# A change to a kernel

A Trainium2 kernel in Tile for eight cores. Each change is traced through the code before it is run; then its result is given, and at the end why.

## The reference

~~~python
import numpy as np
import jax
import jax.numpy as jnp
def _softmax(x, axis=-1):
    return jax.nn.softmax(x, axis=axis)
def _gelu(x):
    return jax.nn.gelu(x, approximate=True)
def _silu(x):
    return jax.nn.silu(x)
def _sigmoid(x):
    return jax.nn.sigmoid(x)
def _layernorm(x, axis=-1, eps=1e-05):
    m = jnp.mean(x, axis=axis, keepdims=True)
    v = jnp.var(x, axis=axis, keepdims=True)
    return (x - m) / jnp.sqrt(v + eps)
def _scatter_add(tgt, idx, src, axis=0):
    return tgt.at[idx].add(src)
def _segment_sum(src, seg, n):
    return jax.ops.segment_sum(src, seg, n)
kernel_name = 'mk_seq_postln_d1_jaxref_r8_63142f'
def setup_float32(seed: int=0):
    np.random.seed(seed)
    _w = jnp.asarray
    def _L0_attn_setup():
        import jax, jax.numpy as jnp
        import numpy as np
        import math
        N_HEAD = 16
        N_EMBD = 128
        HEAD_D = N_EMBD // N_HEAD
        BASE = 1250
        def rope(Y):
            d = Y.shape[-1]
            t = Y.shape[-2]
            theta = BASE ** (-2.0 * jnp.arange(d // 2, dtype=Y.dtype) / d)
            theta2 = jnp.concatenate([theta, theta], axis=0)
            pos = jnp.arange(1, t + 1, dtype=Y.dtype)
            C = pos[:, None] * theta2[None, :]
            cos, sin = (jnp.cos(C), jnp.sin(C))
            Y2 = jnp.concatenate([-Y[..., d // 2:], Y[..., :d // 2]], axis=-1)
            return Y * cos + Y2 * sin
        key = jax.random.key(0)
        ks = jax.random.split(key, 9)
        s = 0.02
        x = jax.random.normal(ks[0], (4, 256, N_EMBD), dtype=jnp.float32)
        Wq = jax.random.normal(ks[1], (N_EMBD, N_EMBD), dtype=jnp.float32) * s
        bq = jnp.zeros((N_EMBD,), dtype=jnp.float32)
        Wk = jax.random.normal(ks[2], (N_EMBD, N_EMBD), dtype=jnp.float32) * s
        bk = jnp.zeros((N_EMBD,), dtype=jnp.float32)
        Wv = jax.random.normal(ks[3], (N_EMBD, N_EMBD), dtype=jnp.float32) * s
        bv = jnp.zeros((N_EMBD,), dtype=jnp.float32)
        Wo = jax.random.normal(ks[4], (N_EMBD, N_EMBD), dtype=jnp.float32) * s
        bo = jnp.zeros((N_EMBD,), dtype=jnp.float32)
        return {'x': x, 'Wq': Wq, 'bq': bq, 'Wk': Wk, 'bk': bk, 'Wv': Wv, 'bv': bv, 'Wo': Wo, 'bo': bo}
    _L0_attn_in = _L0_attn_setup()
    def _L0_ffn_setup():
        import jax, jax.numpy as jnp
        import numpy as np
        key = jax.random.key(0)
        k1, k2, k3 = jax.random.split(key, 3)
        B, S, D, E, H = (4, 256, 128, 8, 128)
        x = jax.random.normal(k1, (B, S, D), dtype=jnp.float32)
        Wg = jax.random.normal(k2, (D, E), dtype=jnp.float32) / np.sqrt(D)
        We = jax.random.normal(k3, (E, D, H), dtype=jnp.float32) / np.sqrt(D)
        be = jnp.zeros((E, H), dtype=jnp.float32)
        return {'x': x, 'Wg': Wg, 'We': We, 'be': be}
    _L0_ffn_in = _L0_ffn_setup()
    _d = {'L0_attn_x': _L0_attn_in['x'], 'L0_attn_Wq': _L0_attn_in['Wq'], 'L0_attn_bq': _L0_attn_in['bq'], 'L0_attn_Wk': _L0_attn_in['Wk'], 'L0_attn_bk': _L0_attn_in['bk'], 'L0_attn_Wv': _L0_attn_in['Wv'], 'L0_attn_bv': _L0_attn_in['bv'], 'L0_attn_Wo': _L0_attn_in['Wo'], 'L0_attn_bo': _L0_attn_in['bo'], 'L0_ffn_Wg': _L0_ffn_in['Wg'], 'L0_ffn_We': _L0_ffn_in['We'], 'L0_ffn_be': _L0_ffn_in['be']}
    _x0 = _d['L0_attn_x']
    _d['L0_attn_x'] = jax.random.normal(jax.random.fold_in(jax.random.key(0), 1), (16, 512, 128), dtype=_x0.dtype)
    del _x0
    return _d
def reference_float32(L0_attn_x, L0_attn_Wq, L0_attn_bq, L0_attn_Wk, L0_attn_bk, L0_attn_Wv, L0_attn_bv, L0_attn_Wo, L0_attn_bo, L0_ffn_Wg, L0_ffn_We, L0_ffn_be):
    def _L0_attn_ref(x, Wq, bq, Wk, bk, Wv, bv, Wo, bo):
        import jax, jax.numpy as jnp
        import numpy as np
        import math
        N_HEAD = 16
        N_EMBD = 128
        HEAD_D = N_EMBD // N_HEAD
        BASE = 1250
        def rope(Y):
            d = Y.shape[-1]
            t = Y.shape[-2]
            theta = BASE ** (-2.0 * jnp.arange(d // 2, dtype=Y.dtype) / d)
            theta2 = jnp.concatenate([theta, theta], axis=0)
            pos = jnp.arange(1, t + 1, dtype=Y.dtype)
            C = pos[:, None] * theta2[None, :]
            cos, sin = (jnp.cos(C), jnp.sin(C))
            Y2 = jnp.concatenate([-Y[..., d // 2:], Y[..., :d // 2]], axis=-1)
            return Y * cos + Y2 * sin
        b, t, _ = x.shape
        def split_heads(y):
            return y.reshape(b, t, N_HEAD, HEAD_D).transpose(0, 2, 1, 3)
        q = split_heads(x @ Wq.T + bq)
        k = split_heads(x @ Wk.T + bk)
        v = split_heads(x @ Wv.T + bv)
        q, k = (rope(q), rope(k))
        scale = math.sqrt(HEAD_D)
        att = jnp.einsum('bhqd,bhkd->bhqk', q, k) / scale
        mask = jnp.tril(jnp.ones((t, t), dtype=bool))
        att = jnp.where(mask, att, -jnp.inf)
        att = jax.nn.softmax(att, axis=-1)
        y = jnp.einsum('bhqk,bhkd->bhqd', att, v)
        y = y.transpose(0, 2, 1, 3).reshape(b, t, N_EMBD)
        return y @ Wo.T + bo
    def _L0_ffn_ref(x, Wg, We, be):
        import jax, jax.numpy as jnp
        import numpy as np
        B, S, D = x.shape
        E = Wg.shape[1]
        T = B * S
        xf = x.reshape(T, D)
        gates = jax.nn.softmax(xf @ Wg, axis=-1)
        top_g, top_i = jax.lax.top_k(gates, 2)
        top_g = top_g / jnp.sum(top_g, axis=-1, keepdims=True)
        tok = jnp.arange(T)
        dispatch = jnp.zeros((E, T), dtype=gates.dtype)
        for i in range(2):
            dispatch = dispatch.at[top_i[:, i], tok].add(top_g[:, i])
        y = jnp.einsum('td,edh->eth', xf, We) + be[:, None, :]
        out = jnp.einsum('et,eth->th', dispatch, y)
        return out.reshape(B, S, -1)
    x = L0_attn_x
    x = _layernorm(x + _L0_attn_ref(x, L0_attn_Wq, L0_attn_bq, L0_attn_Wk, L0_attn_bk, L0_attn_Wv, L0_attn_bv, L0_attn_Wo, L0_attn_bo), axis=-1)
    x = _layernorm(x + _L0_ffn_ref(x, L0_ffn_Wg, L0_ffn_We, L0_ffn_be), axis=-1)
    return x
_drawn_inputs = setup_float32
def setup_float32(seed=0):
    import zlib
    import numpy as np
    out = dict(_drawn_inputs(seed))
    spreads = {'L0_attn_bq': (0.0, 0.8),
     'L0_attn_bk': (0.0, 0.8),
     'L0_attn_bv': (0.0, 0.1),
     'L0_attn_bo': (0.0, 0.1),
     'L0_ffn_be': (0.0, 0.1)}
    factors = {'L0_attn_Wq': 8.0, 'L0_attn_Wk': 5.692}
    for name, (base, spread) in spreads.items():
        noise = np.random.default_rng([zlib.crc32(name.encode()), seed]).standard_normal(out[name].shape)
        drawn = base * np.exp(spread * noise) if base else spread * noise
        out[name] = jnp.asarray(drawn.astype(out[name].dtype))
    for name, factor in factors.items():
        out[name] = (out[name] * factor).astype(out[name].dtype)
    return out
def setup_inputs():
    return {k: jnp.asarray(v).astype(jnp.bfloat16) for k, v in setup_float32(0).items()}
def reference(**inputs):
    out = reference_float32(**{k: v.astype(jnp.float32) for k, v in inputs.items()})
    return jax.tree.map(lambda v: v.astype(jnp.bfloat16), out)
~~~

## The kernel

This version passes the check below. Parts that the changes do not touch are left out, as marked.

~~~python
import numpy as np
import ml_dtypes
from collections import deque
from contextlib import ExitStack
import concourse.bass as bass
from concourse import mybir
BF = mybir.dt.bfloat16
F32 = mybir.dt.float32
AF = mybir.ActivationFunctionType
OP = mybir.AluOpType
AX = mybir.AxisListType
ET = mybir.EngineType
bf16 = ml_dtypes.bfloat16
def input_shard_spec():
    return {"L0_attn_x": (("core_a", "core_b", "hbm"), None, None)}
def _consts():
    c = {}
    I = np.eye(128, dtype=np.float32)
    R = np.zeros((128, 128), np.float32)
    for h in range(16):
        for d in range(8):
            if d < 4:
                R[h * 8 + d + 4, h * 8 + d] = -1.0
            else:
                R[h * 8 + d - 4, h * 8 + d] = 1.0
    C = I - 1.0 / 128
    row0 = np.zeros((128, 128), np.float32)
    row0[0] = 1.0
    c["mats"] = np.concatenate([I, R], 1).astype(bf16)
    c["mats2"] = np.concatenate([C, np.zeros((128, 8)), np.full((128, 1), 1 / 128, np.float32), row0], 1).astype(bf16)
    theta = 1250.0 ** (-2.0 * np.arange(4) / 8)
    pos = np.arange(1, 513)
    ang = theta[:, None].astype(np.float32) * pos[None, :].astype(np.float32)
    cos = np.tile(np.cos(ang), (32, 1))
    sin = np.tile(np.sin(ang), (32, 1))
    s = 1 / np.sqrt(8.0)
    cs = np.stack([cos * s, sin * s, cos, sin], 1).astype(bf16)
    c["cs"] = np.stack([cs[:, :, :256], cs[:, :, 256:]], 0)
    km = np.zeros((128, 16), np.float32)
    for p in range(128):
        km[p, p // 8] = 1
    c["km"] = km
    return c
def kernel(tc, ins, outs):
    nc = tc.nc
    K = _consts()
    x, out = ins["L0_attn_x"], outs[0]
    d_mats = nc.inline_tensor(K["mats"], name="c_mats")
    d_mats2 = nc.inline_tensor(K["mats2"], name="c_mats2")
    d_cs = nc.inline_tensor(K["cs"], name="c_cs")
    d_km = nc.inline_tensor(K["km"], name="c_km")
    W = {k: ins["L0_attn_" + k] for k in ("Wq", "Wk", "Wv", "Wo", "bq", "bk", "bv", "bo")}
    with ExitStack() as es:
        cp = es.enter_context(tc.sbuf_pool(name="const", bufs=1))
        wk = es.enter_context(tc.sbuf_pool(name="work", bufs=5))
        sm = es.enter_context(tc.sbuf_pool(name="small", bufs=5))
        pp = es.enter_context(tc.sbuf_pool(name="ptiles", bufs=20))
        M_BUFS = {"m": 2, "l": 1, "s": 2}
        LO, HI = 1e-30, 1e30
        U = [(0, 0, (0, 1)), (0, 1, (0, 1)), (1, 0, (0, 1)), (1, 1, (0,)), (1, 1, (1,))]
        ps_s = es.enter_context(tc.psum_pool(name="ps_s", bufs=2))
        ps_o = es.enter_context(tc.psum_pool(name="ps_o", bufs=1))
        ps_m = es.enter_context(tc.psum_pool(name="ps_m", bufs=2))
        ps_l = es.enter_context(tc.psum_pool(name="ps_l", bufs=1))
        mats = cp.tile([128, 256], BF, name="mats")
        ident, rotm = mats[:, 0:128], mats[:, 128:256]
        M = cp.tile([128, 265], BF, name="M")
        cen, row0 = M[:, 0:128], M[:, 137:265]
        xsA = cp.tile([128, 4, 2, 128], BF, name="xsA")
        xs = [xsA[:, u] for u in range(4)]
        w_sb = {k: cp.tile([128, 128], BF, name="w" + k) for k in ("Wq", "Wk", "Wv", "Wo")}
        cs = [cp.tile([128, 4, 256], BF, name=f"cs{i}") for i in range(2)]
        km = cp.tile([128, 16], F32, name="km")
        we = cp.tile([128, 8, 128], BF, name="we")
        bcol = {k: cp.tile([128, 1], BF, name="c" + k) for k in ("bq", "bk", "bv", "bo")}
        beS = cp.tile([128, 2, 128], BF, name="beS")
        def ldx(eng, u):
            eng.dma_start(out=xs[u], in_=x[u // 2, (u % 2) * 256:(u % 2) * 256 + 256].rearrange("(t p) d -> p t d", p=128))
        def ldb(eng, k):
            eng.dma_start(out=bcol[k][:], in_=W[k].rearrange("(p o) -> p o", o=1))
        nc.sync.dma_start(out=mats[:], in_=d_mats[:, :])
        nc.scalar.dma_start(out=w_sb["Wq"][:], in_=W["Wq"][:, :])
        ldx(nc.sync, 0)
        nc.scalar.dma_start(out=w_sb["Wk"][:], in_=W["Wk"][:, :])
        ldb(nc.sync, "bq")
        ldb(nc.scalar, "bk")
        nc.scalar.preload_act_table_set("natural_log_exp_and_others")
        nc.sync.dma_start(out=cs[0][:], in_=d_cs[0])
        nc.sync.dma_start(out=km[:], in_=d_km[:, :])
        nc.sync.dma_start(out=w_sb["Wv"][:], in_=W["Wv"][:, :])
        ldx(nc.sync, 1)
        nc.sync.dma_start(out=cs[1][:], in_=d_cs[1])
# ... lines 93 to 95 left out
        nc.sync.dma_start(out=M[:, 128:136], in_=ins["L0_ffn_Wg"][:, :])
        nc.sync.dma_start(out=w_sb["Wo"][:], in_=W["Wo"][:, :])
        ldb(nc.sync, "bv")
        ldb(nc.sync, "bo")
        xall = cp.tile([128, 8, 1024], BF, name="xall")
        rsA = cp.tile([128, 8, 16], F32, name="rsA")
        fl = cp.tile([128, 8], F32, name="fl")
        flall = cp.tile([128, 8, 8], F32, name="flall")
        nc.gpsimd.memzero(fl[:])
        va = [cp.tile([128, 2, 16, 9], BF, name=f"va{u}") for u in range(4)]
        kM = [cp.tile([128, 16, 256], BF, name=f"kM{u}") for u in range(4)]
        epsc = cp.tile([128, 2], F32, name="epsc")
        onesm = cp.tile([128, 512], BF, name="onesm")
        nc.vector.memset(onesm[:], 1.0)
        nc.vector.memset(epsc[:, 0:1], 1e-5)
        nc.vector.memset(epsc[:, 1:2], 1e-10)
# ... lines 112 to 114 left out
        nc.gpsimd.memset(va[1][:], 1.0)
        nc.gpsimd.memset(va[3][:], 1.0)
        nc.gpsimd.dma_start(out=we[:], in_=ins["L0_ffn_We"].rearrange("e d h -> d e h"))
        nc.gpsimd.memzero(beS[:])
        for i in range(2):
            nc.gpsimd.dma_start(out=beS[8 * i:8 * i + 8, i, :], in_=ins["L0_ffn_be"][:, :])
        dr = es.enter_context(tc.tile_pool(name="dram", bufs=1, space=bass.MemoryType.DRAM))
        kc = dr.tile([128, 256], BF, name="kc")
        kd = dr.tile([128, 4096], BF, name="kd")
        kd_diag = bass.AP(kd[:].tensor, kd[:].offset, [[8 * 4096 + 256, 16], [4096, 8], [1, 256]])
        d_disp = [dr.tile([16, 128], BF, name=f"d_disp{i}") for i in range(3)]
        dispB = [cp.tile([128, 16, 128], BF, name=f"dispB{i}") for i in range(3)]
        dpad = [cp.tile([128, 128], BF, name=f"dpad{i}") for i in range(5)]
        for t in dpad:
            nc.gpsimd.memzero(t[:])
        brow = cp.tile([128, 138], BF, name="brow")
        nc.gpsimd.memzero(brow[:])
        wqT = cp.tile([128, 256], BF, name="wqT")
        wkT = cp.tile([128, 256], BF, name="wkT")
        wvT = cp.tile([128, 128], BF, name="wvT")
        woM = cp.tile([128, 138], BF, name="woM")
        brot = cp.tile([128, 2], F32, name="brot")
        bres = cp.tile([128, 1], F32, name="bres")
        csg = cp.tile([128, 8], F32, name="csg")
        xT = [cp.tile([128, 256], BF, name=f"xT{u}") for u in range(4)]
        qT = [cp.tile([128, 256], BF, name=f"qT{u}") for u in range(4)]
        oT = [cp.tile([128, 256], BF, name=f"oT{i}") for i in range(4)]
        res = [cp.tile([128, 2, 128], BF, name=f"res{i}") for i in range(4)]
        every = [cp.tile([128, 8, 256], BF, name=f"every{i}") for i in range(4)]
        def mk(u, heads, kb):
            b, H, qts = U[u]
            qs = [q for q in qts if 2 * H + q >= kb]
            w = 128 * len(qs)
            n = 1024 // w
            return [(u, [(h, kb, i * w, w) for i, h in enumerate(heads[g:g + n])]) for g in range(0, len(heads), n)]
        lo, hi = list(range(8)), list(range(8, 16))
        S = []
        for u, hd, kbs in ((0, lo, (0, 1)), (0, hi, (0, 1)), (1, lo, (0, 1)), (2, lo, (0, 1)), (2, hi, (0, 1)),
                           (1, hi, (0, 1)), (1, lo, (2, 3)), (1, hi, (2, 3)),
                           (3, lo, (2, 0, 1)), (3, hi, (2, 0, 1)), (4, lo, (3, 0, 1, 2)), (4, hi, (3, 0, 1, 2))):
            for kb in kbs:
                S += mk(u, hd, kb)
        clk = {"PE": 1.7, "ACT": 0.0, "DVE": 3.0, "SP": 0.0, "Pool": 0.0}
        exps = [0]
        def free_act():
            return exps[0] >= len(S) and clk["ACT"] + 0.4 < clk["DVE"] + 0.3
        m_live = {"m": [], "l": [], "s": []}
        late = []
        have = {('q', 0), ('k', 0)}
        def mt(shape, dt=F32, nm="m", tag="m"):
            if exps[0] >= len(S) and use_s(tag):
                tag = "s"
            lv = m_live[tag]
            n = M_BUFS[tag]
            assert len(lv) < n or not lv[-n]
            lv.append(True)
            if tag == "s":
                return (tag, len(lv) - 1), ps_s.tile(shape, dt, name=nm, tag="sc")
            return (tag, len(lv) - 1), (ps_m if tag == "m" else ps_l).tile(shape, dt, name=nm, tag=tag)
        m_time = {}
        def tag_time(tag, cnt=1):
            t = 0.0
            lv = m_live[tag]
            for i in range(cnt):
                j = len(lv) + i - M_BUFS[tag]
                if j >= 0:
                    if lv[j]:
                        return None
                    t = max(t, m_time.get((tag, j), 0.0))
            return t
        def use_s(tag):
            a, b = tag_time(tag), tag_time("s")
            return a is None or (b is not None and b < a)
        def mfree(ix):
            m_live[ix[0]][ix[1]] = False
        def wprep(k, dst, n, act, tag="m"):
            ix, p = mt([128, 512], tag=tag)
            nc.tensor.matmul(p[:, :n], w_sb[k][:], mats[:, :n], start=True, stop=True)
            if act:
                nc.scalar.copy(dst[:], p[:, :n])
            else:
                nc.vector.tensor_copy(out=dst[:], in_=p[:, :n])
            mfree(ix)
        def prep_late():
            yield "PE", 0.15, 1
            ix, p = mt([128, 512])
            nc.tensor.matmul(p[:, :137], w_sb["Wo"][:], M[:, :137], start=True, stop=True)
            nc.tensor.matmul(p[:, 256:264], onesm[:, :128], M[:, 128:136], start=True, stop=True)
            yield "DVE", 0.3, 0
            nc.vector.tensor_copy(out=woM[:, :137], in_=p[:, :137])
            nc.vector.tensor_copy(out=csg[:], in_=p[:, 256:264])
            mfree(ix)
            yield "PE", 0.25, 1
            ix, p = mt([128, 512])
            nc.tensor.matmul(p[:1, :137], bcol["bo"][:], M[:, :137], start=True, stop=False)
            nc.tensor.matmul(p[:1, :137], bcol["bv"][:], woM[:, :137], start=False, stop=True)
            nc.tensor.matmul(p[:, 256:257], cen, bcol["bo"][:], start=True, stop=False)
            nc.tensor.matmul(p[:, 256:257], woM[:, 0:128], bcol["bv"][:], start=False, stop=True)
            yield "DVE", 0.3, 0
            nc.vector.tensor_copy(out=brow[:1, :137], in_=p[:1, :137])
            nc.vector.tensor_copy(out=bres[:], in_=p[:, 256:257])
            mfree(ix)
            late.append(True)
        def xpose_pe(w):
            ix, p = mt([128, 2, 128], BF, "mt")
            for i in range(2):
                nc.tensor.transpose(p[:, i], xs[w][:, i], ident)
            return ix, p
        def xpose_dve(w, ixp):
            ix, p = ixp
            nc.vector.tensor_copy(out=xT[w][:], in_=p[:].rearrange("a b c -> a (b c)"))
            mfree(ix)
        def rope_mm(w, src):
            ix, p = mt([128, 2, 256])
            for r in range(2):
                nc.tensor.matmul(p[:, r], src[:, r * 128:(r + 1) * 128], xT[w][:], start=True, stop=True)
            return ix, p
        def rope_dve(w, ixp, dst, bk, bi, ci):
            ix, p = ixp
            t = wk.tile([128, 2, 256], BF, name="ropet")
            for r in range(2):
                bias = bcol[bk][:] if r == 0 else brot[:, bi:bi + 1]
                nc.vector.scalar_tensor_tensor(t[:, r], p[:, r], bias, cs[w % 2][:, ci + r], op0=OP.add, op1=OP.mult)
            nc.vector.tensor_add(dst, t[:, 0], t[:, 1])
            mfree(ix)
        kk = [cp.tile([128, 256], BF, name=f"kk{w}") for w in range(4)]
        def mask(w, h):
            nc.vector.tensor_scalar(kM[w][:, h], kk[w][:], km[:, h:h + 1], None, op0=OP.mult)
        def masks(w):
            if w == 3:
                clk["SP"] = max(clk["SP"], clk["DVE"]) + 5.5
                nc.sync.dma_start(out=kc[:], in_=kk[w][:])
                nc.sync.dma_start(out=kd_diag, in_=kc[:].rearrange("(h j) c -> h j c", j=8))
                nc.sync.dma_start(out=kM[w][:], in_=kd[:].rearrange("p (h c) -> p h c", c=256))
                return
            for h in range(16):
# ... lines 251 to 254 left out
                q = "Pool" if pool else "SP"
                clk[q] = max(clk[q], clk["DVE"]) + (0.5 if pool else 0.56)
                (nc.gpsimd if pool else nc.sync).dma_start(out=kM[w][8 * h:8 * h + 8, h], in_=kk[w][8 * h:8 * h + 8, :])
        def v_pe(w):
            ix, p = mt([128, 2, 128])
            for kb in range(2):
                nc.tensor.matmul(p[:, kb], xT[w][:, kb * 128:(kb + 1) * 128], wvT[:], start=True, stop=True)
            return ix, p
        def v_dve(w, ixp):
            ix, p = ixp
            nc.vector.tensor_copy(out=va[w][:, :, :, 0:8], in_=p[:].rearrange("p k (h d) -> p k h d", d=8))
            mfree(ix)
        def proj_x(w):
            yield "PE", 0.14, 1
            a = xpose_pe(w)
            yield "DVE", 0.2, 0
            xpose_dve(w, a)
        def proj_q(w):
            yield "PE", 0.27, 1
            pq = rope_mm(w, wqT)
            yield "DVE", 1.1, 0
            rope_dve(w, pq, qT[w][:], "bq", 0, 0)
            have.add(("q", w))
        def proj_k(w):
            yield "PE", 0.27, 1
            pk = rope_mm(w, wkT)
            yield "DVE", 1.1 + (0.8 if w == 2 else 0), 0
            rope_dve(w, pk, kk[w][:], "bk", 1, 2)
            masks(w)
            have.add(("k", w))
        def proj_v(w):
            yield "PE", 0.14, 1
            a = v_pe(w)
            yield "DVE", 0.33, 0
            v_dve(w, a)
        def proj(w):
            yield from proj_x(w)
            if w == 1:
                yield from proj_q(w)
            else:
                yield from proj_k(w)
                yield from proj_q(w)
                yield from proj_v(w)
        def proj_kv(w):
            yield from proj_k(w)
            yield from proj_v(w)
        def guard():
            mm = cp.tile([128, 2], F32, name="gmm")
            rsv = rsA[:].rearrange("p a h -> p (a h)")
            yield "DVE", 0.5, 0
            nc.vector.reduce_max(mm[:, 0:1], rsv, axis=AX.X)
            nc.vector.tensor_reduce(mm[:, 1:2], rsv, op=OP.min, axis=AX.X)
            nc.gpsimd.tensor_scalar(mm[:, 0:1], mm[:, 0:1], HI, None, op0=OP.is_le)
            nc.gpsimd.tensor_scalar(mm[:, 1:2], mm[:, 1:2], LO, None, op0=OP.is_ge)
            nc.gpsimd.tensor_tensor(fl[:, 0:1], mm[:, 0:1], mm[:, 1:2], op=OP.mult)
            with tc.collective(replica_groups=[list(range(8))], shared_outs=[flall[:]], sems=1) as cc:
                (recv,) = cc.sems
                inc = cc.remote_dma_broadcast_einops(flall[:], fl[:], remote_sem=recv, repeat="R p f -> S p R f")
                cc.wait_inc(recv, inc, acquire=[flall[:]])
            yield "DVE", 0.2, 0, True, clk["DVE"] + 6.5
            flm = cp.tile([128, 1], BF, name="flm")
            nc.vector.tensor_reduce(flm[:], flall[:, :, 0], op=OP.min, axis=AX.X)
            yield "PE", 0.1, 1
            ix, p = mt([1, 1])
            nc.tensor.matmul(p[:], flm[:], onesm[:, 0:1], start=True, stop=True)
            yield "DVE", 0.1, 0
            nc.vector.tensor_copy(out=fli[:], in_=p[:])
            mfree(ix)
        fli = cp.tile([1, 1], mybir.dt.int32, name="fli")
        def post(u, tail=False):
# ... lines 325 to 328 left out
            po = po_t[u]
            yield "DVE", 0.3 + 0.16 * nt, 0
            qa = b * 4 + H * 2 + qts[0]
            rs = rsA[:, qa:qa + nt]
            nc.vector.reciprocal(rs, po[:, :, :, 8])
            on = wk.tile([128, 2, 16, 8], BF, name="on")[:, :nt]
            nc.vector.tensor_tensor(on, po[:, :, :, 0:8], rs.unsqueeze(3).to_broadcast([128, nt, 16, 8]), op=OP.mult)
            po_free.append(u)
            if len(po_free) == len(U):
                add_gen(guard(), 9, 0.0)
            yield "PE", 0.07 * nt, 1
            ix, p = mt([128, 2, 128], BF, "mt")
            for i in range(nt):
                nc.tensor.transpose(p[:, i], on[:, i].rearrange("p h d -> p (h d)"), ident)
            yield "DVE", 0.07 + 0.07 * nt, 0
            j = min(u, 3)
            nc.vector.tensor_copy(out=oT[j][:, o0:o0 + 128 * nt], in_=p[:, :nt].rearrange("a b c -> a (b c)"))
            mfree(ix)
            o_done.append(j)
            if nt == 1 and o_done.count(j) < 2:
                return
            yield from ffn(xT[w][:], oT[j][:], 2, dpad[j], res[j], tail, None if tail else j)
            with tc.collective(replica_groups=[list(range(8))], shared_outs=[every[j][:]], sems=1) as cc:
                (recv,) = cc.sems
                inc = cc.remote_dma_broadcast_einops(every[j][:], res[j][:].rearrange("p i d -> p (i d)"), remote_sem=recv, repeat="R p f -> S p R f")
                cc.wait_inc(recv, inc, acquire=[every[j][:]])
            nc.sync.dma_start(out=out.rearrange("(r c) (h p i) d -> c h p r (i d)", c=2, h=2, i=2)[b, H], in_=every[j][:])
        def ffn(xTu, oTu, nt, dp, rs_t, tail=False, j=None):
            B = [128, nt, 8]
            xv = xTu.rearrange("d (p i) -> d i p", i=nt)
            ov = oTu.rearrange("d (p i) -> d i p", i=nt)
            yield "PE", 0.22, {"l": 1}, late
            ir, r = mt([128, nt, 256], tag="l")
            for i in range(nt):
                if i:
                    yield "PE", 0.22, 0
                nc.tensor.matmul(r[:, i, :137], row0, brow[:, :137], start=True, stop=False)
                nc.tensor.matmul(r[:, i, :137], xv[:, i], M[:, :137], start=False, stop=False)
                nc.tensor.matmul(r[:, i, :137], ov[:, i], woM[:, :137], start=False, stop=True)
            yield "PE", 0.13 * nt, 1
            ix, p = mt([128, 512])
            nc.tensor.matmul(p[:, :128 * nt], cen, xv, start=True, stop=False)
            nc.tensor.matmul(p[:, :128 * nt], woM[:, 0:128], ov, start=False, stop=True)
            yield "DVE", 0.55 + 0.35 * nt, 0
            lg = sm.tile([128, 2, 8], F32, name="lg")[:, :nt]
            mean = sm.tile([128, 2], F32, name="mean")[:, :nt]
            st = sm.tile([128, 2, 6], F32, name="st")[:, :nt]
            mv = sm.tile([128, 2, 2], F32, name="mv")[:, :nt]
            for i in range(nt):
                nc.vector.bn_stats(st[:, i], r[:, i, 0:128])
            nc.vector.tensor_copy(out=mean, in_=r[:, :, 136])
            for i in range(nt):
                nc.vector.bn_aggr(mv[:, i], st[:, i])
            nc.vector.tensor_tensor(lg, csg[:].unsqueeze(1).to_broadcast(B), mean.unsqueeze(2).to_broadcast(B), op=OP.mult)
            nc.vector.tensor_tensor(lg, r[:, :, 128:136], lg, op=OP.subtract)
            mfree(ir)
            yield "DVE", 0.15 + 0.2 * nt, 0
            top = sm.tile([128, 2, 8], F32, name="top")[:, :nt]
            rcT = wk.tile([128, 256], BF, name="rcT")
            nc.vector.tensor_scalar(rcT[:, :128 * nt], p[:, :128 * nt], bres[:], None, op0=OP.add)
            mfree(ix)
            for i in range(nt):
                nc.vector.max(top[:, i], lg[:, i])
            rcv = rcT[:, :128 * nt].rearrange("d (i p) -> d i p", i=nt)
            yield "ACT", 0.53, 0
            lnv = sm.tile([128, 2], F32, name="lnv")[:, :nt]
            rstd = sm.tile([128, 2], F32, name="rstd")[:, :nt]
            std = sm.tile([128, 2], F32, name="std")[:, :nt]
            nc.scalar.activation(lnv, mv[:, :, 1], AF.Ln, bias=epsc[:, 0:1])
            nc.scalar.activation(rstd, lnv, AF.Exp, scale=-0.5)
            nc.scalar.activation(std, lnv, AF.Exp, scale=0.5)
            yield "DVE", 0.1 + 0.2 * nt, 0
            e = sm.tile([128, 2, 8], F32, name="e")[:, :nt]
            for i in range(nt):
                nc.vector.tensor_scalar(e[:, i], lg[:, i], top[:, i, 0:1], rstd[:, i:i + 1], op0=OP.subtract, op1=OP.mult)
            yield "ACT", 0.11, 0
            ee = sm.tile([128, 2, 8], F32, name="ee")[:, :nt]
            nc.scalar.activation(ee, e, AF.Exp)
            yield "DVE", 0.95 + 0.14 * nt, 0
            em = sm.tile([128, 2, 8], F32, name="em")[:, :nt]
            den = sm.tile([128, 2], F32, name="den")[:, :nt]
            for i in range(nt):
                nc.vector.scalar_tensor_tensor(em[:, i], lg[:, i], top[:, i, 1:2], ee[:, i], op0=OP.is_ge, op1=OP.mult)
            nc.vector.reduce_sum(den, em, axis=AX.X)
            rden = sm.tile([128, 2], F32, name="rden")[:, :nt]
            nc.vector.reciprocal(rden, den)
            dT = sm.tile([128, 128], BF, name="dT")
            if exps[0] > len(S) - 10:
                j = None
            if j is not None:
                disp = dp[:, 16:16 + 8 * nt].rearrange("p (a b) -> p a b", b=8)
            else:
                disp = sm.tile([128, 2, 8], F32, name="disp")[:, :nt]
            nc.vector.tensor_tensor(disp, em, rden.unsqueeze(2).to_broadcast(B), op=OP.mult)
            nc.vector.tensor_tensor(dp[:, 0:8 * nt].rearrange("p (a b) -> p a b", b=8), disp, std.unsqueeze(2).to_broadcast(B), op=OP.mult)
            if j is not None:
                yield "PE", 0.07, 1
                ix, p = mt([128, 128], BF, "mt")
                nc.tensor.transpose(p[:], dp[:], ident)
                yield "DVE", 0.13, 0
                nc.vector.tensor_copy(out=dT[:], in_=p[:])
                mfree(ix)
                nc.sync.dma_start(out=d_disp[j][:], in_=dT[16:32, :])
                nc.sync.dma_start(out=dispB[j][:], in_=d_disp[j][:].unsqueeze(0).to_broadcast([128, 16, 128]))
                t = max(clk["SP"], clk["DVE"]) + 0.6 + 2.4
                clk["SP"] = t + 0.5
                prod = wk.tile([128, 2, 8, 128], BF, name="prod")
                for i in range(nt):
                    yield "DVE", 0.6, 0, True, t + 4.5
                    nc.vector.tensor_tensor(prod[:, i], rcv[:, i].unsqueeze(1).to_broadcast([128, 8, 128]), dispB[j][:, 8 * i:8 * i + 8], op=OP.mult)
                yield "PE", 0.4, {"l": 1}
                ix, acc = mt([128, nt, 128], tag="l")
                for i in range(nt):
                    if i:
                        yield "PE", 0.4, 0
                    nc.tensor.matmul(acc[:, i], rcv[:, i], ident, start=True, stop=False)
                    nc.tensor.matmul(acc[:, i], dT[:], beS[:, i], start=False, stop=False)
                    for ex in range(8):
                        if ex == 4:
                            yield "PE", 0.27, 0
                        nc.tensor.matmul(acc[:, i], prod[:, i, ex], we[:, ex], start=False, stop=(ex == 7))
                yield from ffn_end(nt, ix, acc, mv, rs_t)
                return
            prod = wk.tile([128, 2, 8, 128], BF, name="prod")
            pend = []
            on_act = []
            def dve_prod():
                ix, p, i, eh = pend.pop(0)
                if eh < 0:
                    nc.vector.tensor_copy(out=dT[:], in_=p[:])
                elif on_act.pop(0):
                    for k in range(4):
                        nc.scalar.activation(prod[:, i, eh * 4 + k], p[:, k], AF.Copy, scale=disp[:, i, eh * 4 + k:eh * 4 + k + 1])
                else:
                    nc.vector.tensor_tensor(prod[:, i, eh * 4:eh * 4 + 4], p[:],
                                            disp[:, i, eh * 4:eh * 4 + 4].unsqueeze(2).to_broadcast([128, 4, 128]), op=OP.mult)
                mfree(ix)
            blocks = [(i, eh) for i in range(nt) for eh in range(2)]
            for j, (i, eh) in enumerate(blocks):
                yield "PE", 0.27, 1
                ix, p = mt([128, 4, 128])
                nc.tensor.matmul(p[:], rcv[:, i], we[:, eh * 4:eh * 4 + 4], start=True, stop=True)
                pend.append((ix, p, i, eh))
                if j == 0:
                    on_act.append(False)
                    yield "DVE", 0.6, 0
                    dve_prod()
                    yield "PE", 0.07, 1
                    ix, p = mt([128, 128], BF, "mt")
                    nc.tensor.transpose(p[:], dp[:], ident)
                    pend.append((ix, p, 0, -1))
                    yield "DVE", 0.13, 0
                    dve_prod()
                else:
# ... lines 483 to 485 left out
                    else:
                        yield "DVE", 0.6, 0
                    dve_prod()
            yield "PE", 0.4, {"l": 1}
            ix, acc = mt([128, nt, 128], tag="l")
            for i in range(nt):
                if i:
                    yield "PE", 0.4, 0
                nc.tensor.matmul(acc[:, i], rcv[:, i], ident, start=True, stop=False)
                nc.tensor.matmul(acc[:, i], dT[:], beS[:, i], start=False, stop=False)
                for ex in range(8):
                    if ex == 4:
                        yield "PE", 0.27, 0
                    nc.tensor.matmul(acc[:, i], ident, prod[:, i, ex], start=False, stop=(ex == 7))
            yield from ffn_end(nt, ix, acc, mv, rs_t)
        def ffn_end(nt, ix, acc, mv, rs_t):
            yield "DVE", 0.35 + 0.28 * nt, 0
            st2 = sm.tile([128, 2, 6], F32, name="st2")[:, :nt]
            mv2 = sm.tile([128, 2, 2], F32, name="mv2")[:, :nt]
# ... lines 505 to 508 left out
            vv = sm.tile([128, 2], F32, name="vv")[:, :nt]
            nc.vector.scalar_tensor_tensor(vv, mv[:, :, 1], 1e-5, mv2[:, :, 1], op0=OP.mult, op1=OP.add)
            yield "ACT", 0.43, 0
            nc.scalar.activation(vv, vv, AF.Ln, bias=epsc[:, 1:2])
            rstd2 = sm.tile([128, 2], F32, name="rstd2")[:, :nt]
            nc.scalar.activation(rstd2, vv, AF.Exp, scale=-0.5)
            yield "DVE", 0.32 * nt, 0
            for i in range(nt):
                nc.vector.tensor_scalar(rs_t[:, i], acc[:, i], mv2[:, i, 0:1], rstd2[:, i:i + 1], op0=OP.subtract, op1=OP.mult)
            mfree(ix)
        pts = {}
        blk = {}
# ... lines 521 to 523 left out
        def emit_scores(n):
            u, s = S[n]
            b, H, qts = U[u]
            sc = ps_s.tile([128, 1024], F32, name="sc")
            q1 = (qts[-1] + 1) * 128
            for h, kb, c0, w in s:
                nc.tensor.matmul(sc[:, c0:c0 + w], kM[b * 2 + kb // 2][:, h, (kb % 2) * 128:(kb % 2) * 128 + 128],
                                 qT[b * 2 + H][:, q1 - w:q1], start=True, stop=True)
            return sc
        def emit_exp(n, sc):
            u, s = S[n]
            b, H, qts = U[u]
            pt = pp.tile([128, 1024], BF, name="pt")
            nc.scalar.activation(pt[:], sc[:], AF.Exp)
            pts[n] = pt
            kb, w = s[0][1], s[0][3]
# ... lines 540 to 543 left out
            if 2 * H + q0 == kb:
                v = pt[:].rearrange("p (c x) -> p c x", x=w)[:, :, 0:128]
                nc.gpsimd.affine_select(out=v, in_=v, pattern=[[0, 1024 // w], [1, 128]], compare_op=OP.is_ge,
                                        fill=0.0, base=0, channel_multiplier=-1)
            out_g = []
            for h, _, _, _ in s:
                for q in qts:
                    if (u, q, h) not in done_g and all((u, q, h, k) in blk for k in range(2 * H + q + 1)):
                        done_g.add((u, q, h))
                        out_g.append((u, q, h))
            return out_g
        def emit_pv(g, pe_end):
            u, q, h = g
            b, H, qts = U[u]
            if u not in po_t:
                po_t[u] = ps_o.tile([128, len(qts), 16, 9], F32, name="po")
# ... lines 560 to 571 left out
        gens = []
        def add_gen(g, prio, ready, late_gate=False):
            gens.append([prio, ready, next(g), g])
        with tc.manual_schedule(engines={ET.PE, ET.Activation, ET.DVE}):
            ix, p = mt([128, 512], tag="l")
            for _ in range(5):
                nc.tensor.matmul(p[:], onesm[:, :128], onesm[:], start=True, stop=True)
            mfree(ix)
            wprep("Wq", wqT, 256, True)
            a = xpose_pe(0)
            xpose_dve(0, a)
            wprep("Wk", wkT, 256, True, "s")
            ix, p = mt([128, 512], tag="s")
            nc.tensor.matmul(p[:, 0:1], rotm, bcol["bq"][:], start=True, stop=True)
            nc.tensor.matmul(p[:, 1:2], rotm, bcol["bk"][:], start=True, stop=True)
            nc.vector.tensor_copy(out=brot[:], in_=p[:, :2])
            mfree(ix)
            iq, pq = rope_mm(0, wqT)
            pk = rope_mm(0, wkT)
# ... lines 591 to 594 left out
            tq = wk.tile([128, 2, 256], BF, name="tq")
# ... lines 596 to 613 left out
            N = len(S)
            LAT = 0.22
# ... lines 616 to 624 left out
            def slot_time(k):
                t = 0.0
                for tag, cnt in (k if isinstance(k, dict) else {"m": k}).items():
                    a = tag_time(tag, cnt)
                    if nexp >= N:
                        b = tag_time("s", cnt)
                        a = b if a is None else a if b is None else min(a, b)
                    if a is None:
                        return None
                    t = max(t, a)
                return t
# ... lines 636 to 733 left out
        with tc.If(safe < 128):
# ... lines 735 to 738 left out
            with tc.For_i(0, 16, 1) as bi:
                xb = cp.tile([128, 4, 128], BF, name="s_x")
                nc.sync.dma_start(out=xb[:], in_=xall[:].rearrange("p r (c f) -> p (r c) f", c=2)[:, bass.ds(bi, 1), :].rearrange("p o (t d) -> p (o t) d", d=128))
                xTb = cp.tile([128, 512], BF, name="s_xT")
                qb = cp.tile([128, 512], BF, name="s_q")
                kb_ = cp.tile([128, 512], BF, name="s_k")
                vb = cp.tile([128, 4, 128], BF, name="s_v")
                ob = cp.tile([128, 4, 128], BF, name="s_o")
                oTb = cp.tile([128, 512], BF, name="s_oT")
                kh = cp.tile([128, 512], BF, name="s_kh")
                sb = cp.tile([128, 512], F32, name="s_s")
                pb = cp.tile([128, 512], BF, name="s_p")
                pT = cp.tile([128, 128], BF, name="s_pT")
                tr = cp.tile([128, 2, 256], BF, name="s_t")
                sdp = cp.tile([128, 128], BF, name="s_dp")
                mx = cp.tile([128, 1], F32, name="s_mx")
                sm_ = cp.tile([128, 1], F32, name="s_sm")
                rs_t = [cp.tile([128, 2, 128], BF, name=f"s_r{i}") for i in range(2)]
# ... lines 757 to 777 left out
                for h in range(16):
                    nc.vector.tensor_scalar(kh[:], kb_[:], km[:, h:h + 1], None, op0=OP.mult)
                    for qt in range(4):
# ... lines 781 to 791 left out
                        po_s = ps_o.tile([128, 8], F32, name="po")
# ... lines 793 to 810 left out
~~~

## The check

Each version is built for the chip and then run in the instruction-level simulator with its race detector on. The run must end, and the outputs must be finite and agree with the reference within bounds. A version can fail by a data race, a semaphore race, a deadlock, NaN or inf, wrong values, a read of memory that it has not written, or a refusal by the build. The simulator fills memory that was never written with NaN and refuses most reads of bytes that still belong to an earlier tile. Tile gives a tile its slot at its first write; tiles of one tag take their slots in the order in which the code first writes them, while other ready work may be reordered; a deadlock over slots is found when the kernel is built.

## Change 1, to the kernel above

~~~diff
--- before.py
+++ after.py
@@ -27,7 +27,7 @@
     row0 = np.zeros((128, 128), np.float32)
     row0[0] = 1.0
     c["mats"] = np.concatenate([I, R], 1).astype(bf16)
-    c["mats2"] = np.concatenate([C, np.zeros((128, 8)), np.full((128, 1), 1 / 128, np.float32), row0], 1).astype(bf16)
+    c["mats2"] = np.concatenate([C, np.zeros((128, 16)), row0], 1).astype(bf16)
     theta = 1250.0 ** (-2.0 * np.arange(4) / 8)
     pos = np.arange(1, 513)
     ang = theta[:, None].astype(np.float32) * pos[None, :].astype(np.float32)
@@ -64,8 +64,8 @@
         ps_l = es.enter_context(tc.psum_pool(name="ps_l", bufs=1))
         mats = cp.tile([128, 256], BF, name="mats")
         ident, rotm = mats[:, 0:128], mats[:, 128:256]
-        M = cp.tile([128, 265], BF, name="M")
-        cen, row0 = M[:, 0:128], M[:, 137:265]
+        M = cp.tile([128, 272], BF, name="M")
+        cen, row0 = M[:, 0:128], M[:, 144:272]
         xsA = cp.tile([128, 4, 2, 128], BF, name="xsA")
         xs = [xsA[:, u] for u in range(4)]
         w_sb = {k: cp.tile([128, 128], BF, name="w" + k) for k in ("Wq", "Wk", "Wv", "Wo")}
@@ -127,15 +127,14 @@
         dpad = [cp.tile([128, 128], BF, name=f"dpad{i}") for i in range(5)]
         for t in dpad:
             nc.gpsimd.memzero(t[:])
-        brow = cp.tile([128, 138], BF, name="brow")
+        brow = cp.tile([128, 144], BF, name="brow")
         nc.gpsimd.memzero(brow[:])
         wqT = cp.tile([128, 256], BF, name="wqT")
         wkT = cp.tile([128, 256], BF, name="wkT")
         wvT = cp.tile([128, 128], BF, name="wvT")
-        woM = cp.tile([128, 138], BF, name="woM")
+        woM = cp.tile([128, 144], BF, name="woM")
         brot = cp.tile([128, 2], F32, name="brot")
         bres = cp.tile([128, 1], F32, name="bres")
-        csg = cp.tile([128, 8], F32, name="csg")
         xT = [cp.tile([128, 256], BF, name=f"xT{u}") for u in range(4)]
         qT = [cp.tile([128, 256], BF, name=f"qT{u}") for u in range(4)]
         oT = [cp.tile([128, 256], BF, name=f"oT{i}") for i in range(4)]
@@ -196,22 +195,27 @@
                 nc.vector.tensor_copy(out=dst[:], in_=p[:, :n])
             mfree(ix)
         def prep_late():
+            yield "PE", 0.05, 1
+            ix, p = mt([128, 512])
+            nc.tensor.matmul(p[:, :8], cen, M[:, 128:136], start=True, stop=True)
+            yield "DVE", 0.2, 0
+            nc.vector.tensor_copy(out=M[:, 128:136], in_=p[:, :8])
+            nc.vector.tensor_tensor(M[:, 136:144], p[:, :8], M[:, 128:136], op=OP.subtract)
+            mfree(ix)
             yield "PE", 0.15, 1
             ix, p = mt([128, 512])
-            nc.tensor.matmul(p[:, :137], w_sb["Wo"][:], M[:, :137], start=True, stop=True)
-            nc.tensor.matmul(p[:, 256:264], onesm[:, :128], M[:, 128:136], start=True, stop=True)
-            yield "DVE", 0.3, 0
-            nc.vector.tensor_copy(out=woM[:, :137], in_=p[:, :137])
-            nc.vector.tensor_copy(out=csg[:], in_=p[:, 256:264])
+            nc.tensor.matmul(p[:, :144], w_sb["Wo"][:], M[:, :144], start=True, stop=True)
+            yield "DVE", 0.23, 0
+            nc.vector.tensor_copy(out=woM[:, :144], in_=p[:, :144])
             mfree(ix)
             yield "PE", 0.25, 1
             ix, p = mt([128, 512])
-            nc.tensor.matmul(p[:1, :137], bcol["bo"][:], M[:, :137], start=True, stop=False)
-            nc.tensor.matmul(p[:1, :137], bcol["bv"][:], woM[:, :137], start=False, stop=True)
+            nc.tensor.matmul(p[:1, :144], bcol["bo"][:], M[:, :144], start=True, stop=False)
+            nc.tensor.matmul(p[:1, :144], bcol["bv"][:], woM[:, :144], start=False, stop=True)
             nc.tensor.matmul(p[:, 256:257], cen, bcol["bo"][:], start=True, stop=False)
             nc.tensor.matmul(p[:, 256:257], woM[:, 0:128], bcol["bv"][:], start=False, stop=True)
             yield "DVE", 0.3, 0
-            nc.vector.tensor_copy(out=brow[:1, :137], in_=p[:1, :137])
+            nc.vector.tensor_copy(out=brow[:1, :144], in_=p[:1, :144])
             nc.vector.tensor_copy(out=bres[:], in_=p[:, 256:257])
             mfree(ix)
             late.append(True)
@@ -362,48 +366,44 @@
             for i in range(nt):
                 if i:
                     yield "PE", 0.22, 0
-                nc.tensor.matmul(r[:, i, :137], row0, brow[:, :137], start=True, stop=False)
-                nc.tensor.matmul(r[:, i, :137], xv[:, i], M[:, :137], start=False, stop=False)
-                nc.tensor.matmul(r[:, i, :137], ov[:, i], woM[:, :137], start=False, stop=True)
+                nc.tensor.matmul(r[:, i, :144], row0, brow[:, :144], start=True, stop=False)
+                nc.tensor.matmul(r[:, i, :144], xv[:, i], M[:, :144], start=False, stop=False)
+                nc.tensor.matmul(r[:, i, :144], ov[:, i], woM[:, :144], start=False, stop=True)
             yield "PE", 0.13 * nt, 1
             ix, p = mt([128, 512])
             nc.tensor.matmul(p[:, :128 * nt], cen, xv, start=True, stop=False)
             nc.tensor.matmul(p[:, :128 * nt], woM[:, 0:128], ov, start=False, stop=True)
-            yield "DVE", 0.55 + 0.35 * nt, 0
+            yield "DVE", 0.3 + 0.35 * nt, 0
             lg = sm.tile([128, 2, 8], F32, name="lg")[:, :nt]
-            mean = sm.tile([128, 2], F32, name="mean")[:, :nt]
             st = sm.tile([128, 2, 6], F32, name="st")[:, :nt]
             mv = sm.tile([128, 2, 2], F32, name="mv")[:, :nt]
             for i in range(nt):
                 nc.vector.bn_stats(st[:, i], r[:, i, 0:128])
-            nc.vector.tensor_copy(out=mean, in_=r[:, :, 136])
+            nc.vector.tensor_copy(out=lg, in_=r[:, :, 128:136])
+            nc.vector.tensor_tensor(lg, r[:, :, 136:144], lg, op=OP.add)
             for i in range(nt):
                 nc.vector.bn_aggr(mv[:, i], st[:, i])
-            nc.vector.tensor_tensor(lg, csg[:].unsqueeze(1).to_broadcast(B), mean.unsqueeze(2).to_broadcast(B), op=OP.mult)
-            nc.vector.tensor_tensor(lg, r[:, :, 128:136], lg, op=OP.subtract)
             mfree(ir)
-            yield "DVE", 0.15 + 0.2 * nt, 0
+            yield "DVE", 0.3 + 0.2 * nt, 0
             top = sm.tile([128, 2, 8], F32, name="top")[:, :nt]
             rcT = wk.tile([128, 256], BF, name="rcT")
             nc.vector.tensor_scalar(rcT[:, :128 * nt], p[:, :128 * nt], bres[:], None, op0=OP.add)
             mfree(ix)
             for i in range(nt):
                 nc.vector.max(top[:, i], lg[:, i])
+            e = sm.tile([128, 2, 8], F32, name="e")[:, :nt]
+            nc.vector.tensor_tensor(e, lg, top[:, :, 0:1].to_broadcast(B), op=OP.subtract)
             rcv = rcT[:, :128 * nt].rearrange("d (i p) -> d i p", i=nt)
-            yield "ACT", 0.53, 0
+            yield "ACT", 0.95, 0
             lnv = sm.tile([128, 2], F32, name="lnv")[:, :nt]
             rstd = sm.tile([128, 2], F32, name="rstd")[:, :nt]
             std = sm.tile([128, 2], F32, name="std")[:, :nt]
             nc.scalar.activation(lnv, mv[:, :, 1], AF.Ln, bias=epsc[:, 0:1])
             nc.scalar.activation(rstd, lnv, AF.Exp, scale=-0.5)
+            ee = sm.tile([128, 2, 8], F32, name="ee")[:, :nt]
+            for i in range(nt):
+                nc.scalar.activation(ee[:, i], e[:, i], AF.Exp, scale=rstd[:, i:i + 1])
             nc.scalar.activation(std, lnv, AF.Exp, scale=0.5)
-            yield "DVE", 0.1 + 0.2 * nt, 0
-            e = sm.tile([128, 2, 8], F32, name="e")[:, :nt]
-            for i in range(nt):
-                nc.vector.tensor_scalar(e[:, i], lg[:, i], top[:, i, 0:1], rstd[:, i:i + 1], op0=OP.subtract, op1=OP.mult)
-            yield "ACT", 0.11, 0
-            ee = sm.tile([128, 2, 8], F32, name="ee")[:, :nt]
-            nc.scalar.activation(ee, e, AF.Exp)
             yield "DVE", 0.95 + 0.14 * nt, 0
             em = sm.tile([128, 2, 8], F32, name="em")[:, :nt]
             den = sm.tile([128, 2], F32, name="den")[:, :nt]
~~~

### Trace

Step 1. The hunks, in order.
- `c["mats2"]` goes from 128+8+1+128 = 265 columns to 128+16+128 = 272. The 1/128 column is gone.
- `M` is `[128, 272]`, with `row0 = M[:, 144:272]`.
- `brow` and `woM` have 144 columns. `csg` is removed.
- `prep_late` gains a first stage: one tag "m" PSUM tile, one matmul, and two DVE writes into `M[:, 128:136]` and `M[:, 136:144]`. The `onesm` column-sum matmul goes, and widths 137 become 144.
- `ffn`: the matmuls into `r` are 144 wide. `mean` is removed, `lg` is a copy plus an add, `e` moves to the DVE stage before ACT, and `ee` becomes one ACT exponential per `i` with a pointer scale. One DVE yield and one ACT yield go.

Step 2. Layout of `M`. Do the constant and the slices agree? Columns 0..127 are C, 128..143 are zeros, and 144..271 are the row0 block. `row0 = M[:, 144:272]` covers exactly the last block. The load of `d_mats2` into `M` is among lines 93 to 95, left out and not in the diff. The printed lines show a constant as wide as the tile in both versions, with zero filler where Wg lands (`out=M[:, 128:136], in_=ins["L0_ffn_Wg"]`). That fits a whole-tile load, which would follow the new width, but the line is not visible and remains a small risk.

Step 3. The new stage: `nc.tensor.matmul(p[:, :8], cen, M[:, 128:136], ...)`. It computes cen.T @ Wg, and C = I - 1/128 is symmetric, so the result is Wg minus its column mean. The entries 127/128 and -1/128 are exact in bf16. K is 128, the output is 8 fp32 columns in one bank, and both operands are bf16 in SBUF: legal. Both column ranges come from DMAs into `M`, and Tile orders the reads behind them.

Step 4. The two DVE writes. `tensor_copy(out=M[:, 128:136], in_=p[:, :8])` stores the high part, overwriting Wg after the matmul read it. That is a write after read between PE and DVE, but the copy also needs the matmul's result in `p`, so it cannot run early. Then `tensor_tensor(M[:, 136:144], p[:, :8], M[:, 128:136], op=OP.subtract)` reads one PSUM input and one SBUF input. The PSUM page of the Trainium skill permits at most one tensor input from PSUM on VectorE, which holds here. The second reads what the first just wrote on the same engine; the DRAIN alone would not make that safe, but Tile traces read-after-write and emits the semaphore. The result is p - bf16(p), rounded to bf16: the low part.

Step 5. Does anyone need the raw Wg afterwards? Its printed readers are `M[:, :144]` in `prep_late` and `ffn`, plus the new matmul and the subtract of step 4, which reads the high part. `ffn` is gated by `yield "PE", 0.22, {"l": 1}, late`, and `late.append(True)` comes at the end of `prep_late`, after both writes. No printed reader of column 136 as the mean, or of `csg` and `mean`, remains.

Step 6. PSUM slots of `prep_late`. Tag "m" has 2 slots, and `mt` asserts `not lv[-n]`. The new stage yields `"PE", 0.05, 1`, takes one tile, yields DVE, and calls `mfree(ix)` before the next `yield "PE", 0.15, 1`. It never holds two at once, and each allocation is asked for by a count of 1. The PE's next matmul, `p[:, :144]` with `M[:, :144]`, waits for DVE instructions issued earlier in the trace; those wait on the first matmul, and the subtract also on the copy before it. The order is acyclic, so no slot cycle appears here. The scheduler's driving loop (636 to 733) is left out.

Step 7. `woM` and `brow`. `tensor_copy(out=woM[:, :144], in_=p[:, :144])` fills all 144 columns before `bv` against `woM[:, :144]` uses them. In the next tile, `p[:1, :144]` ends with `stop=True` before `p[:, 256:257]` starts with `start=True` in the same bank. The second start clears bits, not data, and the first group is finished. `brow[:1, :144]` is written, while the other rows are zero from `nc.gpsimd.memzero(brow[:])`. With `row0` having only partition 0 at 1.0 as lhsT, every token receives brow row 0. No unwritten byte is read.

Step 8. `r` is `[128, 2, 256]` fp32: 2 × 1024 B = 2048 B, one bank. For i=0 the three matmuls write columns 0..143, for i=1 columns 256..399. Group i=0 closes before i=1 opens. The slice `r[:, :, 136:144]` lies inside what was written.

Step 9. Are the logits the same quantity? Formerly lg = y·Wg - mean·colsum(Wg), where y is the residual row. That equals y·(C Wg), and now it is y·hi + y·lo. The hi/lo pair holds C Wg to roughly 16 bits, so the direct x part loses almost nothing. The `woM` part is rounded to bf16 as the old `woM` columns were, on the smaller attention term. The sign is right: `OP.add` of the two halves, where lo = p - hi. The expert choice should therefore be about as stable as before.

Step 10. `tensor_copy(out=lg, in_=r[:, :, 128:136])`, then `tensor_tensor(lg, r[:, :, 136:144], lg, op=OP.add)`. There is one PSUM input, and the output equals the SBUF input with the same pattern, so element order is harmless. Both reads of `r`, and the `bn_stats` reads, precede `mfree(ir)`; `bn_aggr` reads only `st`.

Step 11. `e`: `tensor_tensor(e, lg, top[:, :, 0:1].to_broadcast(B), op=OP.subtract)`. The slice is `[128, 2, 1]` broadcast to `[128, 2, 8]`, the same shape form as the existing `unsqueeze(2).to_broadcast(B)`. `top` is filled for i=0 and 1 by `nc.vector.max` just before. All operands are fp32 in SBUF at partition 0, so their quadrants match.

Step 12. ACT: `activation(ee[:, i], e[:, i], AF.Exp, scale=rstd[:, i:i + 1])`. A `[128,1]` scale pointer is legal by the ScalarE page. `rstd` was written by the preceding ACT instruction, and the VectorE page warns that a ScalarE result used as the next op's scale is read stale without a semaphore. Is the edge tracked? Tile traces an instruction's operands and emits the semaphores; `AF.Copy, scale=disp[...]` already uses a pointer scale. The argument is (lg - top)·rstd ≤ 0 up to rounding, so the exponential stays within (0, 1]. It matches the former scaled `e`.

Step 13. Removed yields. `em` consumes `ee` and `lg` after the later DVE yield, and `std` is still written before `dp` uses it. `e` and `ee` are first written in different stages but carry separate tags with 5 buffers; four main-path `ffn` runs fit. `AF.Ln` and `AF.Exp` share the preloaded set. SBUF growth is a few dozen bytes, offset by `csg`.

Step 14. Weighing. No printed line yields a fault. The riskiest new access is the in-place rewrite of `M[:, 128:136]`; it is closed by the copy's dependence on `p[:, :8]` and, for later readers, by `late.append(True)`. What remains uncertain is the unseen `d_mats2` load, which could leave `M[:, 265:272]` unwritten if it named columns, and the unseen scheduler. The forecast is a pass.

Verdict before the run: it passes the check (chance of passing: 87 in 100).

### Result

The version passed the check.

## Why change 1 passed

A near version gave wrong values:

~~~text
AssertionError: relative error 1.089087e-01 > 2e-2
assert 0.10890866902577476 < 0.02
~~~

From that version to this one (the hunks that bear on the fault; 5 others are left out):

~~~diff
--- before.py
+++ after.py
@@ -197,20 +196,25 @@
             mfree(ix)
         def prep_late():
+            yield "PE", 0.05, 1
+            ix, p = mt([128, 512])
+            nc.tensor.matmul(p[:, :8], cen, M[:, 128:136], start=True, stop=True)
+            yield "DVE", 0.2, 0
+            nc.vector.tensor_copy(out=M[:, 128:136], in_=p[:, :8])
+            nc.vector.tensor_tensor(M[:, 136:144], p[:, :8], M[:, 128:136], op=OP.subtract)
+            mfree(ix)
             yield "PE", 0.15, 1
             ix, p = mt([128, 512])
-            nc.tensor.matmul(p[:, :137], w_sb["Wo"][:], M[:, :137], start=True, stop=True)
-            nc.tensor.matmul(p[:, 256:264], onesm[:, :128], M[:, 128:136], start=True, stop=True)
-            yield "DVE", 0.3, 0
-            nc.vector.tensor_copy(out=woM[:, :137], in_=p[:, :137])
-            nc.vector.tensor_copy(out=csg[:], in_=p[:, 256:264])
+            nc.tensor.matmul(p[:, :144], w_sb["Wo"][:], M[:, :144], start=True, stop=True)
+            yield "DVE", 0.23, 0
+            nc.vector.tensor_copy(out=woM[:, :144], in_=p[:, :144])
             mfree(ix)
             yield "PE", 0.25, 1
             ix, p = mt([128, 512])
-            nc.tensor.matmul(p[:1, :137], bcol["bo"][:], M[:, :137], start=True, stop=False)
-            nc.tensor.matmul(p[:1, :137], bcol["bv"][:], woM[:, :137], start=False, stop=True)
+            nc.tensor.matmul(p[:1, :144], bcol["bo"][:], M[:, :144], start=True, stop=False)
+            nc.tensor.matmul(p[:1, :144], bcol["bv"][:], woM[:, :144], start=False, stop=True)
             nc.tensor.matmul(p[:, 256:257], cen, bcol["bo"][:], start=True, stop=False)
             nc.tensor.matmul(p[:, 256:257], woM[:, 0:128], bcol["bv"][:], start=False, stop=True)
             yield "DVE", 0.3, 0
-            nc.vector.tensor_copy(out=brow[:1, :137], in_=p[:1, :137])
+            nc.vector.tensor_copy(out=brow[:1, :144], in_=p[:1, :144])
             nc.vector.tensor_copy(out=bres[:], in_=p[:, 256:257])
             mfree(ix)
@@ -376,10 +380,10 @@
             for i in range(nt):
                 nc.vector.bn_stats(st[:, i], r[:, i, 0:128])
+            nc.vector.tensor_copy(out=lg, in_=r[:, :, 128:136])
+            nc.vector.tensor_tensor(lg, r[:, :, 136:144], lg, op=OP.add)
             for i in range(nt):
                 nc.vector.bn_aggr(mv[:, i], st[:, i])
-            nc.vector.tensor_tensor(lg, csg[:].unsqueeze(1).to_broadcast(B), mv[:, :, 0:1].to_broadcast(B), op=OP.mult)
-            nc.vector.tensor_tensor(lg, r[:, :, 128:136], lg, op=OP.subtract)
             mfree(ir)
-            yield "DVE", 0.35 + 0.2 * nt, 0
+            yield "DVE", 0.3 + 0.2 * nt, 0
             top = sm.tile([128, 2, 8], F32, name="top")[:, :nt]
             rcT = wk.tile([128, 256], BF, name="rcT")
~~~

The place most likely to break was the gate's mean correction. The gate after the first layer norm needs logits (y - mean)·Wg, times rstd. `r[:, i, 0:128]` is already centred, because `M[:, 0:128]`, `woM[:, 0:128]` and `brow` all carry `C = I - 1.0 / 128`. The true mean lived only in column 136, made by the 1/128 column.

The near version multiplies `csg` by `mv[:, :, 0:1]`. That is the mean `bn_aggr` takes of the centred columns, so it is about zero. The subtraction then removes almost nothing and `lg` stays y·Wg. The lost term is mean·colsum(Wg), which differs by expert, so softmax does not cancel it: gates change, and likely some top-2 choices. The message, a relative error of 1.089087e-01 against 2e-2 with finite values, fits; it names no line.

The passing version needs no mean. `nc.tensor.matmul(p[:, :8], cen, M[:, 128:136], start=True, stop=True)` centres the gate weights once. The copy and the subtract split them into a bf16 part and its remainder in columns 128 to 143, and `nc.vector.tensor_tensor(lg, r[:, :, 136:144], lg, op=OP.add)` joins the two products. y·(C Wg) equals the centred logits because C is symmetric.

The deciding rule is the code's algebra.

On a chip. No chip run of this version is shown, and a pass in the simulator leaves that open.

The trace in hindsight. Step 9 decided it: "equals y·(C Wg)" is the identity that the near version breaks, and step 3 found the matmul that makes it true. Recounted and sound: 272 columns in `M`, row0 at 144 to 271, columns 256 to 399 for the second half of `r`, 2048 bytes in one bank, four main-path `ffn` runs. One statement is too wide: the stale read that step 12 cites was measured for an accumulator output used as the next op's scale, while `rstd` is an ordinary activation output. Its conclusion stands, because Tile tracks the operand. Step 14 ranked the in-place rewrite of `M[:, 128:136]` as riskiest, while the near run points to the mean term. Steps 2 and 6 rested on left-out lines, the `d_mats2` load and the scheduler loop. The pass settles both doubts for this check: no unwritten bytes and no slot deadlock were reported.

To carry over. When a change drops or replaces the mean used to correct layer-norm logits, check whether the columns that feed `bn_stats` are already centred. If they are, their `bn_aggr` mean is about zero, and where the gate weights multiply uncentred rows, the centring must sit in the gate weights or come from an uncentred source.
